# A change to a kernel

A Trainium2 kernel in raw Bass. Each change is traced through the code before it is run; then its result is given, and at the end why.

## The inputs

The reference program's inputs, by name, type and shape:

~~~text
x: float32 [16, 256, 512]
ctx_2048: float32 [16, 256, 512]
mask_BxS2_bf1: bool [16, 256]
L0_xattn_theta_w: float32 [128, 256]
L0_xattn_theta_b: float32 [128]
L0_xattn_phi_w: float32 [128, 256]
L0_xattn_phi_b: float32 [128]
L0_xattn_g_w: float32 [128, 256]
L0_xattn_g_b: float32 [128]
L0_xattn_w_w: float32 [256, 128]
L0_xattn_w_b: float32 [256]
L0_xattn_bn_gamma: float32 [256]
L0_xattn_bn_beta: float32 [256]
L0_xattn_bn_mean: float32 [256]
L0_xattn_bn_var: float32 [256]
L1_xattn_Wq: float32 [512, 512]
L1_xattn_Wk: float32 [512, 512]
L1_xattn_Wv: float32 [512, 512]
L1_xattn_Wo: float32 [512, 512]
L1_xattn_ln_gamma: float32 [512]
L1_xattn_ln_beta: float32 [512]
L1_xattn_gate: float32 [1]
~~~

## The kernel

This version passes the check below. Parts that the changes do not touch are left out, as marked.

~~~python
from contextlib import ExitStack
import concourse.bass as bass
from concourse import mybir
F32 = mybir.dt.float32
F32R = mybir.dt.float32r
U8 = mybir.dt.uint8
ALU = mybir.AluOpType
ACT = mybir.ActivationFunctionType
AX = mybir.AxisListType
P = 128
LN_EPS = 1e-5
BN_EPS = 1e-5
def two_layer_cross_attention(
    nc, x, ctx2, mask, wpgT, thT, ww, cols, pgb, wkT, wqT, wvT, woT, mask_bias, out,
):
    B, C, N = x.shape
    CI = thT.shape[1]
    H = 16
    DH = N // H
    KC = C // P
    KN = N // P
    G = H // 4
    RQ = 3 * DH
    R_MASK, R_M = RQ, RQ + 1
    R_ALL = RQ + 3
    SCALE = float(DH) ** -0.5
    assert C == 256 and N == 512 and CI == P and DH == 32
    V_THB, V_GAM, V_BET, V_MEAN, V_VAR, V_WB, V_LG, V_LB, V_GATE = 0, 1, 3, 5, 7, 9, 11, 15, 19
    NV = 20
    with ExitStack() as ctx:
        def sb(name, shape, dt=F32):
            return ctx.enter_context(nc.sbuf_tensor(name, shape, dt))
        def bank(name):
            return ctx.enter_context(nc.psum_tensor(name, [P, 512], F32))
        per = {}
        def sem(name, each_sample):
            s = ctx.enter_context(nc.semaphore(name))
            per[name] = each_sample
            return (s, name)
        def after(eng, s, sample, k):
            value = per[s[1]] * sample + k
            if isinstance(value, int) and value <= 0:
                return
            eng.wait_ge(s[0], value)
        def after_plain(eng, s, sample, k):
            if not isinstance(sample, int):
                eng.wait_ge(vec_in[0], 48)
            after(eng, s, sample, k)
        wpg = sb("wpg", [P, 2, KC, 2 * CI], F32R)
        thw = sb("thw", [P, 2, KC, CI], F32R)
# ... lines 51 to 55 left out
        vec = sb("vec", [P, NV])
# ... lines 57 to 76 left out
        ths = sb("ths", [P, 2, N], F32R)
        x1 = sb("x1", [P, KC, N])
        res = sb("res", [P, KC, N])
        a32 = sb("a32", [P, KN, C])
        kst = sb("kst", [P, H, C], F32R)
        qst = sb("qst", [P, H, C], F32R)
# ... lines 83 to 87 left out
        mx = sb("mx", [P, 2, H])
# ... lines 89 to 97 left out
        aT = cs[:, :, :].rearrange("p a (k t) -> p a k t", k=KN)
        xk = xs[:, :, :].rearrange("p a (k n) -> p a k n", k=KC)
        ck = cs[:, :, :].rearrange("p a (k n) -> p a k n", k=KC)
        gpv = gp[:, :].rearrange("p (m w a c) -> p m w a c", m=KN, w=2, a=2)
        qs = gp[:, :].rearrange("p (a g t) -> p a g t", a=2, g=G)
        ST = [bank("ST0"), bank("ST1")]
        PV = bank("PV")
        CB = [bank("C0"), bank("C1")]
        DB = [bank("D0"), bank("D1")]
        EB = bank("E")
        SB = DB + ST
        vec_in = sem("vec_in", 0)
        stage_in = [sem(f"stage_in{i}", 0) for i in range(6)]
        const_done = sem("const_done", 0)
        stack_set = sem("stack_set", 0)
        ident_set = sem("ident_set", 0)
        qst_set = sem("qst_set", 0)
# ... lines 115 to 126 left out
        wwT_done = sem("wwT_done", 0)
        bias_stored = sem("bias_stored", 0)
        HALF_IN = (2 * 5 + 1) * 16
# ... lines 130 to 139 left out
        pg32_done, pgH_done, pgL_done = sem("pg32_done", 2), sem("pgH_done", 2), sem("pgL_done", 2)
        thH_done, thL_done = sem("thH_done", 1), sem("thL_done", 1)
        a32_done, aH_done, aL_done = sem("a32_done", 4), sem("aH_done", 2), sem("aL_done", 2)
        m32_done, MH_done, ML_done = sem("m32_done", 2), sem("MH_done", 1), sem("ML_done", 1)
        AH_done, AL_done = sem("AH_done", 1), sem("AL_done", 1)
# ... lines 145 to 148 left out
        max_done, mH_done, mL_done = sem("max_done", H), sem("mH_done", 2), sem("mL_done", 2)
        pts_done = sem("pts_done", H)
        exp_done, rec_done, o32_done = sem("exp_done", H), sem("rec_done", G), sem("o32_done", G)
        oH_done, oL_done, out_done = sem("oH_done", 2), sem("oL_done", 2), sem("out_done", 2)
# ... lines 153 to 168 left out
        CUT = [sum(len(stage[m]) for m in range(n + 1)) for n in range(4)]
        big = [(wk, wkT), (wq, wqT), (wv, wvT), (wo, woT)]
        STN = [8 * (k // 8) + 2 * (k % 4) + (k % 8) // 4 for k in range(H)]
# ... lines 172 to 174 left out
            def load_c(s):
                after_plain(sp, aT_full, s, 0)
                sp.dma_start(cin[:, :, :], ctx2[s].rearrange("(k p) n -> p k n", p=P)).then_inc(c_in[0], 16)
            def load_x(s):
                after_plain(sp, x1_done, s, 0)
                after_plain(sp, xL_done, s, 0)
                sp.dma_start(xin[:, :, :], x[s].rearrange("(k p) n -> p k n", p=P)).then_inc(x_in[0], 16)
            def low_rows(s, half, dst, low, row, done):
                after_plain(sp, done, s, half + 1)
                d = dst[:, :, :].rearrange("p (f j g) t -> p f j g t", f=2, j=4)
                for j in range(4):
                    sp.dma_start(d[row:row + DH, half, j, :, :].bitcast(F32),
                                 low[DH * j:DH * j + DH, 2 * half:2 * half + 2, :].bitcast(F32)
                                 ).then_inc(half_in[half][0], 16)
            def high_again(s, half, dst, row, moved):
                after_plain(sp, moved[half], s, 4)
                sp.dma_start(dst[row:row + DH, 8 * half:8 * half + 8, :].bitcast(F32),
                             dst[0:DH, 8 * half:8 * half + 8, :].bitcast(F32)).then_inc(half_in[half][0], 16)
            def stack_k(s, half):
                after_plain(sp, ST_full, s, 8 * half - 8)
                if isinstance(s, int) and s == 0 and half == 0:
                    sp.wait_ge(bias_stored[0], 16)
                    sp.wait_ge(stack_set[0], 1)
                sp.dma_start(kst[R_MASK:R_MASK + 1, 8 * half:8 * half + 8, :].bitcast(F32),
                             mask_bias[s].rearrange("(o n) -> o n", o=1).unsqueeze(1).to_broadcast([1, 8, C])
                             ).then_inc(half_in[half][0], 16)
                low_rows(s, half, kst, ks[:, 1, :, :], 2 * DH, KL_done)
                high_again(s, half, kst, DH, k_moved)
            def stack_q(s, half):
                low_rows(s, half, qst, qs[:, 1, :, :], DH, QL_done)
                high_again(s, half, qst, 2 * DH, q_moved)
            def load_weight(n):
                for k0, k1, place in stage[n]:
                    sp.dma_start(place, big[n][1][k0 * P:k1 * P, :].rearrange("(k p) n -> p k n", p=P)
                                 ).then_inc(stage_in[n][0], 16)
# ... lines 210 to 225 left out
            def turn(cb, nb, pb):
                if pb is not None and cb is not None:
                    load_c(pb)
                if nb is not None:
                    stack_k(nb, 0)
                    if pb is not None:
                        load_x(pb)
                    stack_q(nb, 0)
                    stack_k(nb, 1)
                    stack_q(nb, 1)
                    for half in range(2):
                        for a, s in enumerate((mH_done, mL_done)):
                            after_plain(sp, s, nb, half + 1)
                            sp.dma_start(qst[R_M + a:R_M + a + 1, 8 * half:8 * half + 8, :].bitcast(F32),
                                         mrow[:, a, :].bitcast(F32)).then_inc(mrow_in[0], 16)
                if cb is not None:
                    after_plain(sp, out_done, cb, 2)
                    sp.dma_start(out[cb].rearrange("(k p) n -> p k n", p=P), res[:, :, :]).then_inc(stored[0], 16)
# ... lines 244 to 258 left out
            def make_rstd(s):
                after(pool, ve_done, s, 1)
                pool.tensor_tensor(rstd[:, :], var_eps[:, :], neg_half[:, :], ALU.pow).then_inc(rstd_done[0], 1)
                after(pool, rstd_done, s, 1)
                after(pool, nmean_done, s, 1)
                pool.tensor_tensor(nshift[:, :], nmean[:, :], rstd[:, :], ALU.mult).then_inc(shift_done[0], 1)
            def x_low(s):
                after(pool, xH_done, s, 1)
                pool.tensor_tensor(xs[:, 1, :], xin[:, :, :].rearrange("p k n -> p (k n)"),
                                   xs[:, 0, :].bitcast(F32), ALU.subtract).then_inc(xL_done[0], 1)
            def c_low(s):
                after(pool, cH_done, s, 1)
                pool.tensor_tensor(cs[:, 1, :], cin[:, :, :].rearrange("p k n -> p (k n)"),
                                   cs[:, 0, :].bitcast(F32), ALU.subtract).then_inc(cL_done[0], 1)
# ... lines 273 to 279 left out
            def phi_g_low(s):
                for i in range(2):
                    after(pool, pgH_done, s, i + 1)
                    src = pg32[:, 2 * i:2 * i + 2, :].rearrange("p m (w c) -> p m w c", w=2)
                    pool.tensor_tensor(gpv[:, 2 * i:2 * i + 2, :, 1, :], src,
                                       gpv[:, 2 * i:2 * i + 2, :, 0, :].bitcast(F32),
                                       ALU.subtract).then_inc(pgL_done[0], 1)
            def cut_low(n):
                pool.wait_ge(w_high[0], CUT[n])
                w = big[n][0]
                for k0, k1, place in stage[n]:
                    pool.tensor_tensor(w[:, 1, k0:k1, :], place, w[:, 0, k0:k1, :].bitcast(F32),
                                       ALU.subtract).then_inc(w_low[0], 1)
            phi_g_low(0)
            def turn(cb, nb, pb):
                def out_low(i):
                    after(pool, oH_done, cb, i + 1)
                    pool.tensor_tensor(os_[:, 1, 2 * i:2 * i + 2, :], o32[:, 2 * i:2 * i + 2, :],
                                       os_[:, 0, 2 * i:2 * i + 2, :].bitcast(F32),
                                       ALU.subtract).then_inc(oL_done[0], 1)
                if cb is None:
                    for n in range(1, 4):
                        cut_low(n)
                else:
                    for k in range(H if nb is not None else 0):
                        after(pool, exp_done, cb, k + 1)
                        if k % 4 == 0:
                            after(pool, PV_full, cb, k // 4)
                        pool.tensor_tensor(pts[:, k % 4, :], pt[:, k % 8, 0:C], pt[:, k % 8, C:2 * C],
                                           ALU.add).then_inc(pts_done[0], 1)
                        if k == 11:
                            out_low(0)
                    if nb is None:
                        out_low(0)
                    out_low(1)
                if pb is not None:
                    make_rstd(pb)
                    c_low(pb)
                    x_low(pb)
                    phi_g_low(pb)
# ... lines 320 to 326 left out
        def _(act):
            def x_high(s):
                after(act, x_in, s, 16)
                after(act, Q_full, s, 0)
                act.activation(xs[:, 0, :], xin[:, :, :].rearrange("p k n -> p (k n)"), ACT.Copy).then_inc(xH_done[0], 1)
            def c_high(s):
                after(act, c_in, s, 16)
                after(act, V_full, s, 0)
                act.activation(cs[:, 0, :], cin[:, :, :].rearrange("p k n -> p (k n)"), ACT.Copy).then_inc(cH_done[0], 1)
            def normalise(s):
                after(act, cH_done, s, 1)
                after(act, cL_done, s, 1)
                after(act, rstd_done, s, 1)
                after(act, shift_done, s, 1)
                for k in range(KC):
                    act.activation(cin[:, k, :], cin[:, k, :], ACT.Identity, bias=nshift[:, k:k + 1],
                                   scale=rstd[:, k:k + 1]).then_inc(xhat_done[0], 1)
            def theta_high(s):
                after(act, th_full, s, 1)
                act.activation(ths[:, 0, :], EB[:, :], ACT.Identity,
                               bias=vec[:, V_THB:V_THB + 1]).then_inc(thH_done[0], 1)
            def a_transposed_out(s, cb):
                after(act, aL_done, s, 0)
                if cb is not None:
                    after(act, oL_done, cb, 2)
                for d in range(KN):
                    if d % 2 == 0:
                        after(act, aT_full, s, d // 2 + 1)
                    act.activation(a32[:, d, :], DB[d // 2][:, (d % 2) * C:(d % 2) * C + C], ACT.Identity,
                                   bias=vec[:, V_LB + d:V_LB + d + 1],
                                   scale=vec[:, V_LG + d:V_LG + d + 1]).then_inc(a32_done[0], 1)
                    if d % 2:
                        after(act, a32_done, s, d + 1)
                        after(act, pg_full, s, 2)
                        act.activation(aT[:, 0, d - 1:d + 1, :], a32[:, d - 1:d + 1, :], ACT.Copy
                                       ).then_inc(aH_done[0], 1)
            def cut_high(n):
                act.wait_ge(stage_in[n][0], 16 * len(stage[n]))
                for k0, k1, place in stage[n]:
                    act.activation(big[n][0][:, 0, k0:k1, :], place, ACT.Copy).then_inc(w_high[0], 1)
            c_high(0)
            x_high(0)
            act.wait_ge(vec_in[0], 48)
            act.activation(gate_t[:, :], vec[:, V_GATE:V_GATE + 1], ACT.Tanh).then_inc(gate_done[0], 1)
            normalise(0)
            cut_high(0)
            a_transposed_out(0, None)
            def turn(cb, nb, pb):
                TB = ST if nb is not None else ST + DB
                def exp(k):
                    if cb is None:
                        return
                    if k % 4 == 0:
                        after(act, PV_full, cb, max(k // 4 - 1, 0))
                    if k == 0 and isinstance(cb, int) and cb == 0:
                        act.wait_ge(w_low[0], CUT[3] - 1)
                    after(act, ST_full, cb, k + 1)
                    act.activation(pt[:, k % 8, :], TB[k % len(TB)][:, :], ACT.Exp, scale=SCALE).then_inc(exp_done[0], 1)
                def keep_x1():
                    after(act, stored, cb, 0)
                    after(act, x1_done, cb, 2)
                    act.activation(res[:, :, :], x1[:, :, :], ACT.Copy).then_inc(res_done[0], 1)
                def high(full, bank_, dst, i, done, free, free_k):
                    after(act, free, nb, free_k)
                    after(act, full, nb, i + 1)
                    act.activation(dst[:, 0, 2 * i:2 * i + 2, :], bank_[:, :].rearrange("p (a t) -> p a t", a=2),
                                   ACT.Copy).then_inc(done[0], 1)
# ... lines 394 to 396 left out
                def move(dst, src, half, j, done, moved):
                    after(act, ST_full, nb, 8 * half - 8)
                    after(act, done, nb, half + 1)
                    n = 8 * half + 2 * j
                    act.activation(dst[0:DH, n:n + 2, :], src[DH * j:DH * j + DH, 0, 2 * half:2 * half + 2, :].bitcast(F32),
                                   ACT.Copy).then_inc(moved[half][0], 1)
                k_move = lambda half, j: move(kst, ks, half, j, KH_done, k_moved)
                q_move = lambda half, j: move(qst, qs, half, j, QH_done, q_moved)
                def values(i):
                    if cb is not None:
                        after(act, PV_full, cb, 4)
                    after(act, V_full, nb, i + 1)
                    act.activation(vt[:, i, :], CB[i][:, :], ACT.Copy).then_inc(V_done[0], 1)
                S1, S2 = nb is not None, cb is not None
                exp(0)
                if S1:
                    theta_high(nb)
                exp(1)
                if S1:
                    if cb is None:
                        cut_high(1)
                        cut_high(2)
                exp(2)
# ... lines 420 to 456 left out
                if S1:
                    values(1)
                if pb is not None:
                    x_high(pb)
                    normalise(pb)
                    a_transposed_out(pb, cb)
            turn(None, 0, 1)
            turn(0, 1, 2)
            with act.Fori(1, B - 2) as i:
                turn(i, i + 1, i + 2)
            turn(B - 2, B - 1, None)
            turn(B - 1, None, None)
        @block.vector
        def _(dve):
            def stats(s):
                after(dve, c_in, s, 16)
                for k in range(KC):
                    dve.bn_stats(st6[:, k, :], cin[:, k, :]).then_inc(st6_done[0], 1)
                after(dve, st6_done, s, KC)
                dve.tensor_tensor(mv[:, :, 0], st6[:, :, 1], st6[:, :, 4], ALU.add).then_inc(mv_done[0], 1)
                dve.tensor_tensor(mv[:, :, 1], st6[:, :, 1], st6[:, :, 4], ALU.subtract).then_inc(mv_done[0], 1)
                dve.tensor_tensor(ve[:, :], st6[:, :, 2], st6[:, :, 5], ALU.add).then_inc(mv_done[0], 1)
                after(dve, mv_done, s, 3)
                dve.tensor_scalar(nmean[:, :], mv[:, :, 0], -0.5, None, ALU.mult).then_inc(nmean_done[0], 1)
                dve.tensor_scalar(ve2[:, :], ve[:, :], 1.0 / N, LN_EPS, ALU.mult, ALU.add).then_inc(mv_done[0], 1)
                dve.scalar_tensor_tensor(out=dsq[:, :], in0=mv[:, :, 1], scalar=0.25, in1=mv[:, :, 1],
                                         op0=ALU.mult, op1=ALU.mult).then_inc(mv_done[0], 1)
                after(dve, mv_done, s, 5)
                dve.tensor_tensor(var_eps[:, :], ve2[:, :], dsq[:, :], ALU.add).then_inc(ve_done[0], 1)
            def theta_low(s):
                after(dve, thH_done, s, 1)
                dve.scalar_tensor_tensor(out=ths[:, 1, :], in0=EB[:, :], scalar=vec[:, V_THB:V_THB + 1],
                                         in1=ths[:, 0, :].bitcast(F32), op0=ALU.add,
                                         op1=ALU.subtract).then_inc(thL_done[0], 1)
            def phi_g_high(s, i):
                after(dve, pgL_done, s, 0)
                after(dve, pg_full, s, i + 1)
                dve.tensor_tensor(pg32[:, 2 * i:2 * i + 2, :], CB[i][:, :].rearrange("p (m n) -> p m n", m=2),
                                  bias_pg[:, :].unsqueeze(1).to_broadcast([P, 2, 2 * CI]), ALU.add
                                  ).then_inc(pg32_done[0], 1)
                after(dve, pg32_done, s, i + 1)
                dve.tensor_copy(gpv[:, 2 * i:2 * i + 2, :, 0, :],
                                pg32[:, 2 * i:2 * i + 2, :].rearrange("p m (w c) -> p m w c", w=2)
                                ).then_inc(pgH_done[0], 1)
            dve.memset(qst[RQ:P, :, :].bitcast(F32), 1.0).then_inc(qst_set[0], 1)
            stats(0)
            dve.wait_ge(stage_in[4][0], 16)
            dve.tensor_copy(wpg[:, 0, :, :], s_wpg).then_inc(small_high[0], 1)
            dve.wait_ge(small_high[0], 1)
            dve.tensor_tensor(wpg[:, 1, :, :], s_wpg, wpg[:, 0, :, :].bitcast(F32), ALU.subtract).then_inc(small_low[0], 1)
            after(dve, cH_done, 0, 1)
            dve.tensor_tensor(cs[:, 1, :], cin[:, :, :].rearrange("p k n -> p (k n)"),
                              cs[:, 0, :].bitcast(F32), ALU.subtract).then_inc(cL_done[0], 1)
            dve.wait_ge(vec_in[0], 48)
            dve.tensor_scalar(bn_scale[:, :], vec[:, V_VAR:V_VAR + KC], BN_EPS, None, ALU.add).then_inc(setup_bn[0], 1)
            dve.tensor_scalar(rec[0:B, :], mask8[:, :], 1.0, 3e38, ALU.subtract, ALU.mult).then_inc(mask_done[0], 1)
            dve.wait_ge(mask_done[0], 1)
            dve.tensor_scalar(mask_row[:, :], rec[0:B, :], 1e3, None, ALU.mult).then_inc(setup_v[0], 1)
            dve.wait_ge(stage_in[5][0], 32)
            dve.tensor_copy(thw[:, 0, :, :], s_th).then_inc(small_high[0], 1)
            dve.wait_ge(small_high[0], 2)
            dve.tensor_tensor(thw[:, 1, :, :], s_th, thw[:, 0, :, :].bitcast(F32), ALU.subtract).then_inc(small_low[0], 1)
            dve.wait_ge(setup_g[0], 1)
            dve.tensor_tensor(bn_scale[:, :], bn_tmp[:, :], vec[:, V_GAM:V_GAM + KC], ALU.mult).then_inc(setup_bn[0], 1)
            dve.tensor_tensor(bn_shift[:, :], vec[:, V_WB:V_WB + KC], vec[:, V_MEAN:V_MEAN + KC],
                              ALU.subtract).then_inc(setup_bn[0], 1)
            dve.wait_ge(setup_bn[0], 3)
            dve.tensor_tensor(bn_tmp[:, :], bn_shift[:, :], bn_scale[:, :], ALU.mult).then_inc(setup_bn[0], 1)
# ... lines 525 to 527 left out
            dve.wait_ge(setup_bn[0], 4)
            dve.tensor_tensor(bn_shift[:, :], bn_tmp[:, :], vec[:, V_BET:V_BET + KC], ALU.add).then_inc(setup_bn[0], 1)
            dve.wait_ge(wwT_full[0], 1)
            dve.tensor_copy(wwT[:, 0, :], EB[:, 0:C]).then_inc(wwT_done[0], 1)
            dve.wait_ge(wwT_done[0], 1)
            dve.tensor_tensor(wwT[:, 1, :], EB[:, 0:C], wwT[:, 0, :].bitcast(F32), ALU.subtract).then_inc(wwT_done[0], 1)
            phi_g_high(0, 0)
            phi_g_high(0, 1)
            dve.wait_ge(w_high[0], 1)
            dve.tensor_tensor(wk[:, 1, :, :], stage[0][0][2], wk[:, 0, :, :].bitcast(F32), ALU.subtract).then_inc(wk_low[0], 1)
            dve.wait_ge(gate_done[0], 1)
            def turn(cb, nb, pb):
                def low(done_h, bank_, dst, hi, i, s, done):
                    after(dve, done_h, s, i + 1)
                    dve.tensor_tensor(dst, bank_[:, :].rearrange("p (a t) -> p a t", a=2), hi.bitcast(F32),
                                      ALU.subtract).then_inc(done[0], 1)
                AB = [PV] if nb is not None else [PV, EB]
                def attended(g):
                    if cb is None:
                        return
                    if g == 0:
                        if nb is not None:
                            after(dve, aL_done, nb, 2)
                        after(dve, oL_done, cb, 0)
                    after(dve, PV_full, cb, g + 1)
                    if len(AB) > 1:
                        after(dve, o32_done, cb, g)
                    src = AB[g % len(AB)]
                    dve.reciprocal(rec[:, :], src[:, C:2 * C]).then_inc(rec_done[0], 1)
                    after(dve, rec_done, cb, g + 1)
                    dve.tensor_tensor(o32[:, g, :], src[:, 0:C], rec[:, :], ALU.mult).then_inc(o32_done[0], 1)
                    if g % 2:
                        i = g // 2
                        after(dve, O_full, cb, 0)
                        after(dve, o32_done, cb, g + 1)
                        dve.tensor_copy(os_[:, 0, g - 1:g + 1, :], o32[:, g - 1:g + 1, :]).then_inc(oH_done[0], 1)
                if nb is not None:
                    for i in range(2):
                        after(dve, aH_done, nb, i + 1)
                        dve.tensor_tensor(aT[:, 1, 2 * i:2 * i + 2, :], a32[:, 2 * i:2 * i + 2, :],
                                          aT[:, 0, 2 * i:2 * i + 2, :].bitcast(F32), ALU.subtract).then_inc(aL_done[0], 1)
                    theta_low(nb)
                    after(dve, M_full, nb, 1)
                    dve.tensor_scalar(m32[:, 0, :], PV[:, 0:P], 1.0 / N, None, ALU.mult).then_inc(m32_done[0], 1)
                    after(dve, m32_done, nb, 1)
                    dve.scalar_tensor_tensor(out=m32[:, 1, :], in0=PV[:, P:2 * P], scalar=1.0 / N, in1=m32[:, 0, :],
                                             op0=ALU.mult, op1=ALU.add).then_inc(m32_done[0], 1)
                    after(dve, m32_done, nb, 2)
                    dve.tensor_copy(ms[:, 0, :], m32[:, 1, :]).then_inc(MH_done[0], 1)
                    after(dve, MH_done, nb, 1)
                    dve.tensor_tensor(ms[:, 1, :], m32[:, 1, :], ms[:, 0, :].bitcast(F32),
                                      ALU.subtract).then_inc(ML_done[0], 1)
                    after(dve, A_full, nb, 1)
                    dve.tensor_copy(as_[:, 0, :], EB[:, 0:C]).then_inc(AH_done[0], 1)
                    after(dve, AH_done, nb, 1)
                    dve.tensor_tensor(as_[:, 1, :], EB[:, 0:C], as_[:, 0, :].bitcast(F32),
                                      ALU.subtract).then_inc(AL_done[0], 1)
                k_low = lambda i: low(KH_done, DB[i], ks[:, 1, 2 * i:2 * i + 2, :], ks[:, 0, 2 * i:2 * i + 2, :],
                                      i, nb, KL_done)
# ... lines 587 to 590 left out
                def sum_x1():
                    if cb is not None:
                        after(dve, res_done, cb, 1)
                    for i in range(KC):
                        after(dve, wy_full, nb, i + 1)
                        dve.scalar_tensor_tensor(out=x1[:, i, :], in0=CB[i][:, :], scalar=bn_shift[:, i:i + 1],
                                                 in1=xin[:, i, :], op0=ALU.add, op1=ALU.add).then_inc(x1_done[0], 1)
                def maximum(n):
                    after(dve, pre_full, nb, n + 1)
                    dve.tensor_reduce(mx[:, :, n], SB[n % 4][:, :].rearrange("p (a s) -> p a s", a=2),
                                      AX.X, ALU.max).then_inc(max_done[0], 1)
                def maxima_rows(half):
                    after(dve, mT_full, nb, half + 1)
                    after(dve, mrow_in, nb, 32 * half)
                    dve.tensor_copy(mrow[:, 0, :], PV[0:H // 2, 0:C]).then_inc(mH_done[0], 1)
                    after(dve, mH_done, nb, half + 1)
                    dve.tensor_tensor(mrow[:, 1, :], PV[0:H // 2, 0:C], mrow[:, 0, :].bitcast(F32),
                                      ALU.subtract).then_inc(mL_done[0], 1)
                OB = [EB, EB] if nb is not None else CB
                def final(i):
                    after(dve, O_full, cb, i + 1)
                    if nb is not None:
                        after(dve, res_done, cb, 1)
                    else:
                        after(dve, stored, cb, 0)
                    dve.scalar_tensor_tensor(out=res[:, i, :], in0=OB[i][:, :], scalar=gate_t[:, 0:1],
                                             in1=(x1 if nb is None else res)[:, i, :], op0=ALU.mult, op1=ALU.add).then_inc(out_done[0], 1)
                S1, S2 = nb is not None, cb is not None
                if S1:
# ... lines 620 to 634 left out
                    attended(2)
                if S1:
                    q_low(1)
                if S2:
                    attended(3)
                if S1:
                    for n in range(9):
                        maximum(n)
                    maximum(9)
                    maxima_rows(0)
                    for n in range(10, 14):
                        maximum(n)
                if S2:
                    final(0)
                if pb is not None:
                    phi_g_high(pb, 0)
                if S1:
                    maximum(14)
                    maximum(15)
                if S2:
                    final(1)
                if S1:
                    maxima_rows(1)
                if pb is not None:
                    phi_g_high(pb, 1)
            turn(None, 0, 1)
            turn(0, 1, 2)
            with dve.Fori(1, B - 2) as i:
                turn(i, i + 1, i + 2)
            turn(B - 2, B - 1, None)
            turn(B - 1, None, None)
        @block.tensor
        def _(pe):
            PASSES = ((0, 0), (0, 1), (1, 0))
            def product(dst, depth, left, right, only=None):
                jobs = [(k, a, b) for k in range(depth) for a, b in PASSES]
                last = None
                for n, (k, a, b) in enumerate(jobs):
                    if only is None or n in only:
                        last = pe.matmul(dst, left(a, k), right(b, k), start=(n == 0), stop=(n == len(jobs) - 1))
                return last
            def a_transposed(s_, nb):
                after(pe, xhat_done, s_, 2)
                for d in range(KN):
                    if d % 2 == 0 and nb is not None:
                        after(pe, max_done, nb, 13 + d // 2)
                    for s in range(KC):
                        last = pe.transpose(DB[d // 2][:, (d % 2) * C + s * P:(d % 2) * C + (s + 1) * P],
                                            cin[:, s, d * P:(d + 1) * P], ident[:, :])
                    if d % 2:
                        last.then_inc(aT_full[0], 1)
            def phi_g(s, i, nb):
                after(pe, cH_done, s, 1)
                after(pe, cL_done, s, 1)
                if nb is not None:
                    after(pe, V_done, nb, i + 1)
                for m in (2 * i, 2 * i + 1):
                    last = product(CB[i][:, (m % 2) * 256:(m % 2) * 256 + 256], KC,
                                   lambda a, k: ck[:, a, k, m * P:(m + 1) * P], lambda b, k: wpg[:, b, k, :])
                last.then_inc(pg_full[0], 1)
            def theta(s, cb):
                after(pe, xH_done, s, 1)
                after(pe, xL_done, s, 1)
                if cb is not None:
                    after(pe, out_done, cb, 2)
                else:
                    after(pe, AL_done, s, 0)
                product(EB[:, :], KC, lambda a, k: thw[:, a, k, :], lambda b, k: xk[:, b, k, :]
                        ).then_inc(th_full[0], 1)
            pe.wait_ge(small_low[0], 1)
            phi_g(0, 0, None)
            phi_g(0, 1, None)
            pe.wait_ge(const_done[0], 3)
            pe.wait_ge(ww_scaled[0], 2)
            for k in range(KC):
                last = pe.transpose(EB[:, k * P:(k + 1) * P], s_ww[:, k, :], ident[:, :])
            last.then_inc(wwT_full[0], 1)
            a_transposed(0, None)
            pe.wait_ge(small_low[0], 2)
            pe.wait_ge(wwT_done[0], 2)
            theta(0, None)
            def turn(cb, nb, pb):
                def m_product():
                    after(pe, pgL_done, nb, 2)
                    if cb is not None:
                        after(pe, mL_done, cb, 2)
                    for m in range(KN):
                        for a in range(2):
                            last = pe.matmul(PV[:, 0:2 * P], gpv[:, m, 1, a, :],
                                             gpv[:, m, 0, :, :].rearrange("p a c -> p (a c)"),
                                             start=(m == 0 and a == 0), stop=(m == KN - 1 and a == 1))
                    last.then_inc(M_full[0], 1)
                def a_product():
                    after(pe, ML_done, nb, 1)
                    after(pe, thL_done, nb, 1)
                    product(EB[:, 0:C], 1, lambda a, k: ms[:, a, :], lambda b, k: wwT[:, b, :]).then_inc(A_full[0], 1)
                def w_y():
                    after(pe, AL_done, nb, 1)
                    for i in range(KC):
                        product(CB[i][:, :], 1, lambda a, k: as_[:, a, i * P:(i + 1) * P],
                                lambda b, k: ths[:, b, :]).then_inc(wy_full[0], 1)
                def x1_transposed():
                    after(pe, x1_done, nb, 2)
                    for d in range(KN):
                        for s in range(KC):
                            last = pe.transpose(CB[d // 2][:, (d % 2) * C + s * P:(d % 2) * C + (s + 1) * P],
                                                x1[:, s, d * P:(d + 1) * P], ident[:, :])
                        if d % 2:
                            last.then_inc(x1T_full[0], 1)
                def k_tile(g):
                    if g == 0:
                        pe.wait_ge(wk_low[0], 1) if isinstance(nb, int) and nb == 0 else None
                        after(pe, aL_done, nb, 2)
                    last = product(DB[g // 2][:, (g % 2) * C:(g % 2) * C + C], KN,
                                   lambda a, k: wk[:, a, k, g * P:(g + 1) * P], lambda b, k: aT[:, b, k, :])
                    if g % 2:
                        last.then_inc(K_full[0], 1)
                def q_tile(g):
                    if g == 0:
                        pe.wait_ge(w_low[0], CUT[1] - 1) if isinstance(nb, int) and nb == 0 else None
                        after(pe, x1TL_done, nb, 2)
                    if g % 2 == 0:
                        after(pe, KL_done, nb, g // 2 + 1)
                    last = product(DB[g // 2][:, (g % 2) * C:(g % 2) * C + C], KN,
                                   lambda a, k: wq[:, a, k, g * P:(g + 1) * P], lambda b, k: x1T[:, b, k, :])
                    if g % 2:
                        last.then_inc(Q_full[0], 1)
                def scores(n):
                    if n == 0:
                        if isinstance(nb, int) and nb == 0:
                            pe.wait_ge(qst_set[0], 1)
                    if n % 8 == 0:
                        after(pe, half_in[n // 8], nb, HALF_IN)
                    if n < 2:
                        after(pe, QL_done, nb, n + 1)
                    elif n >= 4:
                        after(pe, max_done, nb, n - 3)
                    elif cb is not None:
                        after(pe, exp_done, cb, 13 + n)
                    for t in range(2):
                        last = pe.matmul(SB[n % 4][:, t * C:(t + 1) * C], qst[0:R_MASK + 1, n, t * P:(t + 1) * P],
                                         kst[0:R_MASK + 1, n, :], start=True, stop=True)
                    last.then_inc(pre_full[0], 1)
                def maxima_transposed(half):
                    after(pe, max_done, nb, 8 * half + 8)
                    if half == 1:
                        after(pe, mL_done, nb, 1)
                    elif cb is not None:
                        after(pe, o32_done, cb, G)
                    else:
                        after(pe, m32_done, nb, 2)
                    for t in range(2):
                        last = pe.transpose(PV[0:H // 2, t * P:(t + 1) * P], mx[:, t, 8 * half:8 * half + 8], ident[:, :])
                    last.then_inc(mT_full[0], 1)
                TB = ST if nb is not None else ST + DB
                AB = [PV] if nb is not None else [PV, EB]
                def scores_t(k):
# ... lines 792 to 800 left out
                    for s in range(2):
                        last = pe.matmul(TB[k % len(TB)][:, s * C:(s + 1) * C], kst[0:R_ALL, n, s * P:(s + 1) * P],
                                         qst[0:R_ALL, n, :], start=True, stop=True)
                    last.then_inc(ST_full[0], 1)
                def attend(g):
                    if cb is None:
                        return
                    if g == 0:
                        after(pe, V_done, cb, 2)
                        after(pe, mL_done, cb, 2)
                        if nb is not None:
                            after(pe, m32_done, nb, 2)
                    after(pe, exp_done, cb, 4 * g + 4)
                    if g >= len(AB):
                        after(pe, o32_done, cb, g - len(AB) + 1)
                    elif g == 1:
                        after(pe, out_done, cb, 0)
                    dst = AB[g % len(AB)]
                    for s in range(2):
                        for j in range(4):
                            h = 4 * g + j
                            pe.matmul(dst[DH * j:DH * j + DH, 0:C], vt[:, s, DH * h:DH * h + DH],
                                      pt[:, (g % 2) * 4 + j, s * C:(s + 1) * C], start=(s == 0), stop=(s == 1))
                    if nb is None:
                        for s in range(2):
                            for j in range(4):
                                last = pe.matmul(dst[DH * j:DH * j + DH, C:2 * C], ones[:, :],
                                                 pt[:, (g % 2) * 4 + j, s * C:(s + 1) * C], start=(s == 0), stop=(s == 1))
                    else:
                        after(pe, pts_done, cb, 4 * g + 4)
                        for j in range(4):
                            last = pe.matmul(dst[DH * j:DH * j + DH, C:2 * C], ones[:, :], pts[:, j, :],
                                             start=True, stop=True)
                    last.then_inc(PV_full[0], 1)
                def v_matmuls(lo, hi):
                    for q in range(lo, hi):
                        i, w = divmod(q, 12)
                        last = product(CB[i][:, :], KN, lambda a, k: aT[:, a, k, i * P:(i + 1) * P],
                                       lambda b, k: wv[:, b, k, :], only=(w,))
                        if w == 11:
                            last.then_inc(V_full[0], 1)
                def o_matmuls(lo, hi):
                    for q in range(lo, hi):
                        i, w = divmod(q, 12)
                        if w == 0:
                            if isinstance(cb, int) and cb == 0:
                                pe.wait_ge(w_low[0], CUT[3] - 1)
                            if nb is not None and i == 0:
                                after(pe, AL_done, nb, 1)
                            elif nb is not None:
                                after(pe, out_done, cb, 1)
                        if w % 6 == 0:
                            after(pe, oL_done, cb, w // 6 + 1)
                        last = product((CB[i] if nb is None else EB)[:, :], KN, lambda a, k: os_[:, a, k, i * P:(i + 1) * P],
                                       lambda b, k: wo[:, b, k, :], only=(w,))
                        if w == 11:
                            last.then_inc(O_full[0], 1)
                S1, S2 = nb is not None, cb is not None
                beside = {k: [] for k in range(-1, H)}
# ... lines 860 to 878 left out
                if S1:
                    pe.wait_ge(w_low[0], CUT[2] - 1) if isinstance(nb, int) and nb == 0 else None
                    v_matmuls(0, 3 if S2 else 24)
                if S2:
                    attend(G - 1)
                V_AT = {0: (3, 6), 1: (6, 10), 2: (10, 13), 3: (13, 17), 4: (17, 19), 5: (19, 21), 6: (21, 24)}
                O_AT = {n: (2 * n - 14, 2 * n - 12) for n in range(7, 13)} | {14: (12, 14), 15: (14, 16)}
                for n in range(H):
                    if S1:
                        scores(n)
                        if S2 and n in V_AT:
                            v_matmuls(*V_AT[n])
                        if n == 9:
                            maxima_transposed(0)
                    if S1 and S2 and n in O_AT:
                        o_matmuls(*O_AT[n])
                    if pb is not None and n == 13:
                        phi_g(pb, 0, nb)
                if S1 and S2:
                    o_matmuls(16, 24)
                if S1:
                    maxima_transposed(1)
                if not S1:
                    for part in range(2):
                        for i in range(2):
                            o_matmuls(12 * i + 6 * part, 12 * i + 6 * part + 6)
                if pb is not None:
                    phi_g(pb, 1, nb)
                    a_transposed(pb, nb)
                    theta(pb, cb)
            turn(None, 0, 1)
            turn(0, 1, 2)
            with pe.Fori(1, B - 2) as i:
                turn(i, i + 1, i + 2)
            turn(B - 2, B - 1, None)
            turn(B - 1, None, None)
def kernel(**inputs):
# ... lines 916 to 919 left out
    def by_partition(name):
        return a[name].reshape(-1, 128).T
# ... lines 922 to 941 left out
    args = [nc.dram_tensor(k, v.shape, mybir.dt.from_np(v.dtype), kind="ExternalInput").ap()
            for k, v in arrays.items()]
    B, C, N = a["x"].shape
    args.append(nc.dram_tensor("mask_bias", (B, C), F32, kind="Internal").ap())
    args.append(nc.dram_tensor("out", (B, C, N), F32, kind="ExternalOutput").ap())
# ... lines 947 to 950 left out
~~~

## The check

Each version is built for the chip and then run in the instruction-level simulator with its race detector on. The run must end, and the outputs must be finite and agree with the reference within bounds. A version can fail by a data race, a semaphore race, a deadlock, NaN or inf, wrong values, a read of memory that it has not written, or a refusal by the build. The simulator fills memory that was never written with NaN and refuses most reads of bytes that still belong to an earlier tile.

## Change 1, to the kernel above

~~~diff
--- before.py
+++ after.py
@@ -105,7 +105,7 @@
         CB = [bank("C0"), bank("C1")]
         DB = [bank("D0"), bank("D1")]
         EB = bank("E")
-        SB = DB + ST
+        SB = [(DB + ST)[n % 4] if n < 10 else ST[n % 2] for n in range(H)]
         vec_in = sem("vec_in", 0)
         stage_in = [sem(f"stage_in{i}", 0) for i in range(6)]
         const_done = sem("const_done", 0)
@@ -343,7 +343,7 @@
                                    scale=rstd[:, k:k + 1]).then_inc(xhat_done[0], 1)
             def theta_high(s):
                 after(act, th_full, s, 1)
-                act.activation(ths[:, 0, :], EB[:, :], ACT.Identity,
+                act.activation(ths[:, 0, :], CB[0][:, :], ACT.Identity,
                                bias=vec[:, V_THB:V_THB + 1]).then_inc(thH_done[0], 1)
             def a_transposed_out(s, cb):
                 after(act, aL_done, s, 0)
@@ -371,6 +371,7 @@
             normalise(0)
             cut_high(0)
             a_transposed_out(0, None)
+            theta_high(0)
             def turn(cb, nb, pb):
                 TB = ST if nb is not None else ST + DB
                 def exp(k):
@@ -409,8 +410,6 @@
                     act.activation(vt[:, i, :], CB[i][:, :], ACT.Copy).then_inc(V_done[0], 1)
                 S1, S2 = nb is not None, cb is not None
                 exp(0)
-                if S1:
-                    theta_high(nb)
                 exp(1)
                 if S1:
                     if cb is None:
@@ -460,6 +459,7 @@
                     x_high(pb)
                     normalise(pb)
                     a_transposed_out(pb, cb)
+                    theta_high(pb)
             turn(None, 0, 1)
             turn(0, 1, 2)
             with act.Fori(1, B - 2) as i:
@@ -485,7 +485,7 @@
                 dve.tensor_tensor(var_eps[:, :], ve2[:, :], dsq[:, :], ALU.add).then_inc(ve_done[0], 1)
             def theta_low(s):
                 after(dve, thH_done, s, 1)
-                dve.scalar_tensor_tensor(out=ths[:, 1, :], in0=EB[:, :], scalar=vec[:, V_THB:V_THB + 1],
+                dve.scalar_tensor_tensor(out=ths[:, 1, :], in0=CB[0][:, :], scalar=vec[:, V_THB:V_THB + 1],
                                          in1=ths[:, 0, :].bitcast(F32), op0=ALU.add,
                                          op1=ALU.subtract).then_inc(thL_done[0], 1)
             def phi_g_high(s, i):
@@ -498,6 +498,11 @@
                 dve.tensor_copy(gpv[:, 2 * i:2 * i + 2, :, 0, :],
                                 pg32[:, 2 * i:2 * i + 2, :].rearrange("p m (w c) -> p m w c", w=2)
                                 ).then_inc(pgH_done[0], 1)
+            def a_low(s):
+                for i in range(2):
+                    after(dve, aH_done, s, i + 1)
+                    dve.tensor_tensor(aT[:, 1, 2 * i:2 * i + 2, :], a32[:, 2 * i:2 * i + 2, :],
+                                      aT[:, 0, 2 * i:2 * i + 2, :].bitcast(F32), ALU.subtract).then_inc(aL_done[0], 1)
             dve.memset(qst[RQ:P, :, :].bitcast(F32), 1.0).then_inc(qst_set[0], 1)
             stats(0)
             dve.wait_ge(stage_in[4][0], 16)
@@ -535,6 +540,8 @@
             phi_g_high(0, 1)
             dve.wait_ge(w_high[0], 1)
             dve.tensor_tensor(wk[:, 1, :, :], stage[0][0][2], wk[:, 0, :, :].bitcast(F32), ALU.subtract).then_inc(wk_low[0], 1)
+            a_low(0)
+            theta_low(0)
             dve.wait_ge(gate_done[0], 1)
             def turn(cb, nb, pb):
                 def low(done_h, bank_, dst, hi, i, s, done):
@@ -562,11 +569,6 @@
                         after(dve, o32_done, cb, g + 1)
                         dve.tensor_copy(os_[:, 0, g - 1:g + 1, :], o32[:, g - 1:g + 1, :]).then_inc(oH_done[0], 1)
                 if nb is not None:
-                    for i in range(2):
-                        after(dve, aH_done, nb, i + 1)
-                        dve.tensor_tensor(aT[:, 1, 2 * i:2 * i + 2, :], a32[:, 2 * i:2 * i + 2, :],
-                                          aT[:, 0, 2 * i:2 * i + 2, :].bitcast(F32), ALU.subtract).then_inc(aL_done[0], 1)
-                    theta_low(nb)
                     after(dve, M_full, nb, 1)
                     dve.tensor_scalar(m32[:, 0, :], PV[:, 0:P], 1.0 / N, None, ALU.mult).then_inc(m32_done[0], 1)
                     after(dve, m32_done, nb, 1)
@@ -597,7 +599,7 @@
                                                  in1=xin[:, i, :], op0=ALU.add, op1=ALU.add).then_inc(x1_done[0], 1)
                 def maximum(n):
                     after(dve, pre_full, nb, n + 1)
-                    dve.tensor_reduce(mx[:, :, n], SB[n % 4][:, :].rearrange("p (a s) -> p a s", a=2),
+                    dve.tensor_reduce(mx[:, :, n], SB[n][:, :].rearrange("p (a s) -> p a s", a=2),
                                       AX.X, ALU.max).then_inc(max_done[0], 1)
                 def maxima_rows(half):
                     after(dve, mT_full, nb, half + 1)
@@ -638,25 +640,32 @@
                 if S2:
                     attended(3)
                 if S1:
-                    for n in range(9):
-                        maximum(n)
-                    maximum(9)
-                    maxima_rows(0)
-                    for n in range(10, 14):
+                    for n in range(10):
                         maximum(n)
                 if S2:
                     final(0)
+                if S1:
+                    maximum(10)
+                    maxima_rows(0)
+                    maximum(11)
+                    maximum(12)
                 if pb is not None:
                     phi_g_high(pb, 0)
                 if S1:
+                    maximum(13)
+                if pb is not None:
+                    phi_g_high(pb, 1)
+                if S1:
                     maximum(14)
                     maximum(15)
+                if pb is not None:
+                    a_low(pb)
+                if S1:
+                    maxima_rows(1)
+                if pb is not None:
+                    theta_low(pb)
                 if S2:
                     final(1)
-                if S1:
-                    maxima_rows(1)
-                if pb is not None:
-                    phi_g_high(pb, 1)
             turn(None, 0, 1)
             turn(0, 1, 2)
             with dve.Fori(1, B - 2) as i:
@@ -677,7 +686,7 @@
                 after(pe, xhat_done, s_, 2)
                 for d in range(KN):
                     if d % 2 == 0 and nb is not None:
-                        after(pe, max_done, nb, 13 + d // 2)
+                        after(pe, max_done, nb, 9 + d // 2)
                     for s in range(KC):
                         last = pe.transpose(DB[d // 2][:, (d % 2) * C + s * P:(d % 2) * C + (s + 1) * P],
                                             cin[:, s, d * P:(d + 1) * P], ident[:, :])
@@ -692,14 +701,11 @@
                     last = product(CB[i][:, (m % 2) * 256:(m % 2) * 256 + 256], KC,
                                    lambda a, k: ck[:, a, k, m * P:(m + 1) * P], lambda b, k: wpg[:, b, k, :])
                 last.then_inc(pg_full[0], 1)
-            def theta(s, cb):
+            def theta(s):
                 after(pe, xH_done, s, 1)
                 after(pe, xL_done, s, 1)
-                if cb is not None:
-                    after(pe, out_done, cb, 2)
-                else:
-                    after(pe, AL_done, s, 0)
-                product(EB[:, :], KC, lambda a, k: thw[:, a, k, :], lambda b, k: xk[:, b, k, :]
+                after(pe, pg32_done, s, 1)
+                product(CB[0][:, :], KC, lambda a, k: thw[:, a, k, :], lambda b, k: xk[:, b, k, :]
                         ).then_inc(th_full[0], 1)
             pe.wait_ge(small_low[0], 1)
             phi_g(0, 0, None)
@@ -711,8 +717,7 @@
             last.then_inc(wwT_full[0], 1)
             a_transposed(0, None)
             pe.wait_ge(small_low[0], 2)
-            pe.wait_ge(wwT_done[0], 2)
-            theta(0, None)
+            theta(0)
             def turn(cb, nb, pb):
                 def m_product():
                     after(pe, pgL_done, nb, 2)
@@ -726,10 +731,14 @@
                     last.then_inc(M_full[0], 1)
                 def a_product():
                     after(pe, ML_done, nb, 1)
-                    after(pe, thL_done, nb, 1)
+                    if cb is not None:
+                        after(pe, out_done, cb, 0)
+                    else:
+                        pe.wait_ge(wwT_done[0], 2)
                     product(EB[:, 0:C], 1, lambda a, k: ms[:, a, :], lambda b, k: wwT[:, b, :]).then_inc(A_full[0], 1)
                 def w_y():
                     after(pe, AL_done, nb, 1)
+                    after(pe, thL_done, nb, 1)
                     for i in range(KC):
                         product(CB[i][:, :], 1, lambda a, k: as_[:, a, i * P:(i + 1) * P],
                                 lambda b, k: ths[:, b, :]).then_inc(wy_full[0], 1)
@@ -768,11 +777,11 @@
                     if n < 2:
                         after(pe, QL_done, nb, n + 1)
                     elif n >= 4:
-                        after(pe, max_done, nb, n - 3)
+                        after(pe, max_done, nb, n - 3 if n < 12 else n - 1)
                     elif cb is not None:
                         after(pe, exp_done, cb, 13 + n)
                     for t in range(2):
-                        last = pe.matmul(SB[n % 4][:, t * C:(t + 1) * C], qst[0:R_MASK + 1, n, t * P:(t + 1) * P],
+                        last = pe.matmul(SB[n][:, t * C:(t + 1) * C], qst[0:R_MASK + 1, n, t * P:(t + 1) * P],
                                          kst[0:R_MASK + 1, n, :], start=True, stop=True)
                     last.then_inc(pre_full[0], 1)
                 def maxima_transposed(half):
@@ -882,30 +891,33 @@
                 if S2:
                     attend(G - 1)
                 V_AT = {0: (3, 6), 1: (6, 10), 2: (10, 13), 3: (13, 17), 4: (17, 19), 5: (19, 21), 6: (21, 24)}
-                O_AT = {n: (2 * n - 14, 2 * n - 12) for n in range(7, 13)} | {14: (12, 14), 15: (14, 16)}
+                O_AT = {n: (3 * n - 21, 3 * n - 18) for n in range(7, 11)}
                 for n in range(H):
                     if S1:
                         scores(n)
                         if S2 and n in V_AT:
                             v_matmuls(*V_AT[n])
-                        if n == 9:
+                        if n == 10:
                             maxima_transposed(0)
                     if S1 and S2 and n in O_AT:
                         o_matmuls(*O_AT[n])
-                    if pb is not None and n == 13:
-                        phi_g(pb, 0, nb)
+                    if pb is not None:
+                        if n in (11, 12):
+                            phi_g(pb, n - 11, nb)
+                        if n == 13:
+                            a_transposed(pb, nb)
+                        if n == 14:
+                            theta(pb)
                 if S1 and S2:
-                    o_matmuls(16, 24)
+                    o_matmuls(12, 18)
                 if S1:
                     maxima_transposed(1)
+                if S1 and S2:
+                    o_matmuls(18, 24)
                 if not S1:
                     for part in range(2):
                         for i in range(2):
                             o_matmuls(12 * i + 6 * part, 12 * i + 6 * part + 6)
-                if pb is not None:
-                    phi_g(pb, 1, nb)
-                    a_transposed(pb, nb)
-                    theta(pb, cb)
             turn(None, 0, 1)
             turn(0, 1, 2)
             with pe.Fori(1, B - 2) as i:
~~~

### Trace

1. The hunks in order.
 - `SB` becomes a list of 16: n=0..9 cycle D0, D1, ST0, ST1; n=10..15 alternate ST0, ST1.
 - `theta_high` and `theta_low` read C0 instead of E. ACT calls `theta_high` in the prologue and at the end of a turn with `pb`.
 - DVE gains `a_low(s)`, called with `theta_low` in the prologue and the previous turn; the old blocks at turn start go.
 - `maximum` uses `SB[n]`. The DVE tail becomes max 0-9, final(0), max 10, rows(0), max 11-12, phi_g_high 0, max 13, phi_g_high 1, max 14-15, a_low, rows(1), theta_low, final(1).
 - `a_transposed` waits `max_done` 9 and 10, not 13 and 14.
 - `theta` writes C0 and waits `pg32_done` 1; the waits on `out_done`, `AL_done` and the prologue `wwT_done` go.
 - `a_product` drops `thL_done` and gains `out_done(cb,0)` or `wwT_done` 2; `w_y` gains `thL_done`.
 - `scores` waits n-1 from n=12 on.
 - PE: O jobs 0-11 at n=7..10, maxima_transposed(0) at n=10, phi_g at n=11 and 12, a_transposed at 13, theta at 14, then O 12-17, maxima_transposed(1), O 18-23.

2. Score banks. n=4..9 reuse the bank of n-4, with wait n-3. n=10 takes ST0, last used by n=6: the wait is 7, so maximum(6) is done. n=11 takes ST1 after n=7: wait 8. n=12 takes ST0 after n=10: wait 11. n=13: wait 12 covers maximum(11). n=14: 13, and n=15: 14. Every reuse is covered exactly. The final readers of ST0 and ST1 remain 14 and 15, as with the old `n % 4`, so a wait in the left-out lines of `scores_t` keeps its meaning.

3. D banks. D0 is last read by maximum(8), count 9; D1 by maximum(9), count 10. `after(pe, max_done, nb, 9 + d // 2)` gives 9 for d=0 and 10 for d=2. No score with n>=10 touches D0 or D1, so the transposes at n=13 are not overwritten by scores 14 and 15. The next turn's `k_tile` writes them after `aL_done` 2, which follows `aH_done` and hence ACT's reads.

4. C0 and C1. `phi_g(pb, i)` waits `V_done` i+1, so ACT's copy of each V bank is finished. Is C0 free at theta? The wait `pg32_done(s,1)` comes from the `tensor_tensor` that is the only reader of phi_g's C0. Theta then fills C0; ACT waits `th_full`; DVE waits `thH_done`, so the two engines do not read the bank together. The next printed writer of C0 is `w_y`, which now waits `thL_done` 1. In the prologue theta(0) waits count 1 from `phi_g_high(0, 0)`. The move is ordered at both ends.

5. E, after the removed waits. Turn (None,0,1): a_product waits `wwT_done` 2, covering both DVE reads of E. Turn (0,1,2): `out_done(0,0)` is value 0, so no wait is emitted. The last reader of E is then `AL_done` of sample 0, and PE waited for that in w_y(0). Turn 1: the wait is 2, set by final(1) of sample 0. A middle turn i waits 2i. O job q=0 waits `AL_done(nb,1)`; q=12 waits `out_done(cb,1)`, i.e. final(0). With nb None, attend g=1 waits `out_done(cb,0)`. Each hand-over is covered.

6. ths. `theta_high(pb)` now writes while w_y(nb) might still read. `th_full` is attached to the last theta matmul, issued after w_y on PE; the Trainium skill's page "TensorE: Matmul & The Clock Gate" says matmuls complete in program order. Those reads are therefore over. The low half follows through `thH_done`. In the prologue both theta calls stand where the first turn had them, since `exp(0)` returns for cb None.

7. cs/aT. Does `a_low(pb)` destroy ck low while phi_g reads it? It waits `aH_done`, and ACT issues that only after `pg_full` 2, both phi_g products complete. V of nb ended at n=6, and `c_high` waits `V_full`. Pool's c_low write is ordered through PE's `cL_done` wait. a32 is protected by `after(act, aL_done, s, 0)` and, with cb, by `oL_done` 2.

8. gp is also qs. `phi_g_high(pb,0)` is now issued after maximum(12), one maximum earlier than before. DVE has met `pre_full` 13 by then, and PE passed `half_in[1] >= HALF_IN` at n=8. That count contains the low-row DMAs and `high_again`, itself after `q_moved` 4. So DMA and ACT have left qs in both halves. Pool's `phi_g_low` follows `pgH_done`. gpv for nb was consumed by m_product long before.

9. Deadlock trace, middle turn.
 - PE at n=7 needs oL 1, and at n=9 (q=6) oL 2. Pool produces the first after attended(1) and the second after attended(3), and both of these precede DVE's maxima.
 - PE n=10: max 7, then the transpose needs max 8 and o32 G; jobs 9-11 give `O_full` 1. DVE does maximum 0-9, then final(0), which PE reaches without maximum(10).
 - DVE maximum(10) and rows(0) need scores(10) and mT 1, both already issued.
 - PE n=11 needs max 8; phi_g 0 needs cH, cL and V_done. Scores(12) needs 11. phi_g 1 needs V_done 2. Scores(13) needs 12. DVE supplies 11, 12 and 13 in sequence, then phi_g_high 0, which gives pg32.
 - a_transposed needs `xhat_done`: ACT's x_high and normalise use the load, make_rstd and c_low, none needing maxima of n>=10 in printed lines. Scores(14) needs 13. theta needs xL and pg32 1. Scores(15) needs 14, i.e. maximum(13), which precedes DVE's wait for pg_full 2.
 - maximum(15), a_low (aT_full and pg_full both already issued), rows(1). Before it, PE does O 12-17 with `out_done` 1 met, then the transpose with max 16 and mL 1.
 - theta_low needs ACT's theta_high, which needs th_full. final(1) needs `O_full` 2 from jobs 18-23, which wait on nothing later in DVE.
 The circle does not form.

10. First turn, (None,0,1). Pool does cut_low(1..3) before c_low(1), which PE now needs before scores(12). It was already needed before scores(14). `cut_high(3)` and the SP loads stand in left-out lines of `turn` and of the sync block; printed lines put no late maximum in front of them. Last turns: pb None skips all new calls; at (B-1,None,None) the final calls and O jobs use C0 and C1 as before.

11. PV and mrow. maxima_transposed(0) waits o32 G, or m32 2 in the first turn; (1) waits mL 1; next m_product waits `mL_done(cb,2)`. rows(1) waits `mrow_in` 32, and SP needs only mH and mL 1 for that. Writes to mx columns 8, 9 and 10 do not meet the transpose of columns 0-7.

12. Prologue. DVE a_low(0) waits for ACT's a_transposed_out(0), which needs aT_full and pg_full from PE; PE needs wwT inputs from Pool and DVE and nothing after a_low. Counts stay at two aL and one thL per sample, each from DVE alone, so no count has a second incrementer. The new operands, a PSUM bank of 512 fp32 and one PSUM input per DVE instruction, are legal.

13. Weighing. No fault has appeared in the printed lines. The riskiest new access is theta into C0 straight after phi_g; `after(pe, pg32_done, s, 1)` closes it before, and `after(pe, thL_done, nb, 1)` in `w_y` after. What remains is the left-out part of `turn`, chiefly the order of `beside` jobs and staging. The forecast is a pass.

Verdict before the run: it passes the check (chance of passing: 87 in 100).

### Result

The version passed the check.

## Why change 1 passed

A near version deadlocked:

~~~text
DeadlockException: Deadlock detected!
simulate(): machine quiescent with 49 timeline(s) still parked — deadlock:
  core 0 I-117: parked on SemWait { wait: SyncWait { sync_type: semaphore, id: 147, ant_name: Some("ST_full"), wait_mode: sem_ge_imm, wait_value: Some(8), wait_reg: None }, receive_overhead_ns: 0 }
  core 0 I-1365: parked on SemWait { wait: SyncWait { sync_type: semaphore, id: 139, ant_name: Some("A_full"), wait_mode: sem_ge_imm, wait_value: Some(2), wait_reg: None }, receive_overhead_ns: 7 }
[cut]
~~~

From that version to this one:

~~~diff
--- before.py
+++ after.py
@@ -733,5 +733,5 @@
                     after(pe, ML_done, nb, 1)
                     if cb is not None:
-                        after(pe, out_done, cb, 2)
+                        after(pe, out_done, cb, 0)
                     else:
                         pe.wait_ge(wwT_done[0], 2)
~~~

The easiest break is the E-bank guard moved from `theta` to `a_product`. Old `theta(pb, cb)` stood at the end of a turn, after that turn's O matmuls, so `after(pe, out_done, cb, 2)` could be met there. `a_product` belongs to the start of the next turn's chain, where cb is one sample on. `out_done` counts 2 per sample, so `after(pe, out_done, cb, 0)` asks for 2·cb: the finals of earlier samples, E's readers in the previous turn. For cb = 0 no wait is emitted; E's last reads were closed by `AL_done` in `w_y` of sample 0.

The near version asked for 2·cb + 2. In `turn(0, 1, 2)` that is 2, which needs `final(0)` and `final(1)` of sample 0. Both need `O_full`, from O matmuls that PE issues later in its own stream. DVE meanwhile stands at `after(dve, A_full, nb, 1)`, value 2 for nb = 1, matching the message's `A_full` wait of 2. The `ST_full` wait of 8 is likely a follower. The deciding rule comes from the code: a queue cannot wait for a count that its own later instructions must enable.

On a chip. No chip run of this version is shown, and a pass in the simulator leaves that open.

The trace in hindsight. The forecast was right. Step 5 decided it: it put the `out_done` wait at 2i for a middle turn and none for cb = 0, and named E's last readers. Step 9's deadlock trace began at n=7, so it never tested this wait for a cycle, although step 5's values answer that. The bank reuse waits (7, 8, 11, 12, 13, 14 for n=10 to 15) and O jobs 0-11 at n=7..10 recount correctly. Steps 10 and 12 rested partly on left-out lines: staging, SP loads and the inputs of `wwT`. The pass settles the doubt about `beside` and staging for the simulator only.

To carry over. When a bank guard moves from the end of one turn to the start of the next, recompute its sample and count: it must name readers in the earlier turn, not ones that the same queue enables later.
